# A change to a kernel

A Trainium2 kernel in raw Bass. Each change is traced through the code before it is run; then its result is given, and at the end why.

## The inputs

From the reference program:

~~~python
kernel_name = 'mk_gnn_preln_d1_gnn_r8_42dbf4'
_drawn_inputs = setup_inputs
def setup_inputs(seed: int=0):
    np.random.seed(seed)
    _w = jnp.asarray
    def _rec_inputs():
        import jax
        import jax.numpy as jnp
        _gk = jax.random.key(seed)
        x = -0.0003713 + 1 * jax.random.normal(jax.random.fold_in(_gk, 1), (12500, 128), jnp.float32)
        src = jax.random.randint(jax.random.fold_in(_gk, 2), (200000,), 0, 12500, jnp.int32)
        dst = jax.random.randint(jax.random.fold_in(_gk, 3), (200000,), 0, 12500, jnp.int32)
        _o = jnp.argsort(dst, stable=True)
        src = src[_o]
        dst = dst[_o]
        edge_weight = jax.random.uniform(jax.random.fold_in(_gk, 12), (200000,), jnp.float32, 0.0, 0.999999)
        return (x, src, dst, edge_weight)
    x, src, dst, edge_weight = _rec_inputs()
    def _L0_gnn_setup():
        import jax
        import jax.numpy as jnp
        import numpy as np
        N = 12500
        D = 128
        M = 200000
        TOPK = 16
        DECAY_LAMBDA = 1.0
        key = jax.random.key(seed)
        ks = jax.random.split(key, 7)
        scale = 1.0 / np.sqrt(D)
        return {'node_feats': jax.random.normal(ks[0], (N, D), jnp.float32), 'edge_index': jax.random.randint(ks[1], (2, M), 0, N, dtype=jnp.int64), 'edge_dt': jax.random.uniform(ks[2], (M,), jnp.float32), 'W_self': jax.random.normal(ks[3], (D, D), jnp.float32) * scale, 'W_msg': jax.random.normal(ks[4], (D, D), jnp.float32) * scale, 'W_Q': jax.random.normal(ks[5], (D, D), jnp.float32) * scale, 'W_K': jax.random.normal(ks[6], (D, D), jnp.float32) * scale}
    _L0_gnn_all = _L0_gnn_setup()
    _L0_gnn_in = {k: v for k, v in _L0_gnn_all.items() if k in ('W_self', 'W_msg', 'W_Q', 'W_K')}
    del _L0_gnn_all
    return {'x': x, 'src': src, 'dst': dst, 'edge_weight': edge_weight, 'L0_gnn_W_self': _L0_gnn_in['W_self'], 'L0_gnn_W_msg': _L0_gnn_in['W_msg'], 'L0_gnn_W_Q': _L0_gnn_in['W_Q'], 'L0_gnn_W_K': _L0_gnn_in['W_K']}
def setup_inputs(seed=0):
    import zlib
    import numpy as np
    out = dict(_drawn_inputs(seed))
    spreads = {}
    factors = {}
    for name, (base, spread) in spreads.items():
        noise = np.random.default_rng([zlib.crc32(name.encode()), seed]).standard_normal(out[name].shape)
        drawn = base * np.exp(spread * noise) if base else spread * noise
        out[name] = jnp.asarray(drawn.astype(out[name].dtype))
    for name, factor in factors.items():
        out[name] = (out[name] * factor).astype(out[name].dtype)
    return out
~~~

## The kernel

This version passes the check below. Parts that the changes do not touch are left out, as marked.

~~~python
import itertools
import concourse.bass as bass
from concourse import mybir
from contextlib import ExitStack
class Line:
    def __init__(self, sem, names):
        self.sem, self.names = sem, names
        self.done = 0
    def mark(self, ins, b, name):
        at = b * len(self.names) + self.names.index(name)
        assert at == self.done, (b, name, self.done)
        self.done += 1
        ins.then_inc(self.sem, 1)
    def at(self, b, name):
        return b * len(self.names) + self.names.index(name) + 1
    def wait(self, eng, b, name):
        if b >= 0:
            eng.wait_ge(self.sem, self.at(b, name))
def gnn_kernel(nc, x, src, dst, ew, w_self, w_msg, w_q, w_k, out):
    f32, i32, bf16, i16 = mybir.dt.float32, mybir.dt.int32, mybir.dt.bfloat16, mybir.dt.int16
    ALU, ACT, AX = mybir.AluOpType, mybir.ActivationFunctionType, mybir.AxisListType
    N, D, M = 12500, 128, 200000
    NB, B = 125, 100
    T, TP, SLOT = 18, 18, 48
    DW = 3 * SLOT + 2
    CAP = T * 128
    RUN = 1600
    NR = M // RUN
    CUT = 400
    MP = M + CAP
    ROWS = 98
    SCALE = 1.0 / D ** 0.5
    NEG = -3.0e38
    TAKEN = -3.4e38
    LEAST = -2.0e38
    TINY = 1.0e-30
    EPS = 1e-5
    GG = [4, 4, 4, 2, 4]
    GQ = [4, 4, 4, 4, 2]
    OC = [0, 6, 12, 18]
    RED = [8, 10]
    GP = [5, 5, 4, 4]
    SURE = 16
    AHEAD = 8
    CH = [16, 16, 16, 16, 16, 18]
    NCH = len(CH)
    C0 = [sum(CH[:c]) for c in range(NCH + 1)]
    RAW = 4
    NE = 7
    NI = 6
    LEAD_AT = 79
    LEAD_LESS = 34
    NM = 3
    PIECE = 4
    LEAD = 5
    CP = [1, 1, 1, 1, 1, 5]
    H = nc.dram_tensor("H_table", [N, D], f32, kind="Internal").ap()
    D16 = nc.dram_tensor("D16_table", [1, MP], i16, kind="Internal").ap()
    META = nc.dram_tensor("META_table", [4, MP], f32, kind="Internal").ap()
    ctx = ExitStack()
    with ctx:
        def sb(name, shape, dt=f32):
            return ctx.enter_context(nc.sbuf_tensor(name, shape, dt))
        def pb(name):
            return ctx.enter_context(nc.psum_tensor(name, [128, 512], f32))
        def sem(name):
            return ctx.enter_context(nc.semaphore(name))
# ... lines 68 to 76 left out
        A = sb("A", [128, 128])
        WsT = sb("WsT", [128, 128])
# ... lines 79 to 81 left out
        X = sb("X", [128, ROWS, 128])
# ... lines 83 to 95 left out
        Z = sb("Z", [128, 2 * T * 128])
# ... lines 97 to 115 left out
        MR = [sb(f"MR{q}", [128, 128]) for q in range(NM)]
        dec_ = [sb(f"dec{q}", [128, TP]) for q in range(NI)]
# ... lines 118 to 121 left out
        hT = [sb(f"hT{q}", [128, 128]) for q in range(5)]
        G3 = [sb(f"G3{q}", [128, 3, 128], bf16) for q in range(2)]
        Gr = sb("Gr", [128, 128])
        Et = [sb(f"E{q}", [128, T * 128]) for q in range(2)] + [Z[:, 0:T * 128], Z[:, T * 128:2 * T * 128]] + [
            X[:, a:a + T, :].rearrange("p t d -> p (t d)") for a in (26 - T, 26, 26 + T)]
        P = X[:, 26 + 2 * T:26 + 3 * T, :].rearrange("p t d -> p (t d)")
        junk = X[:, 26 + 3 * T:26 + 4 * T, :].rearrange("p t d -> p (t d)")
        OT = [sb(f"OT{q}", [128, T, 128], bf16) for q in range(3)]
        O = [sb(f"O{q}", [128, T * 128], bf16) for q in range(3)]
        D01 = [sb(f"D01{q}", [128, T, SLOT], bf16) for q in range(NI)]
        Dm = sb("Dm", [128, T, DW], bf16)
        DmW = Dm[:, :, :].rearrange("p t c -> p (t c)").bitcast(f32).rearrange("p (t c) -> p t c", t=T)
        srct = Z[0:NR, RUN:2 * RUN]
        dect = sb("dect", [NR, RUN])
        XL = X[0:NR, 73:98, :].rearrange("p r d -> p (r d)")
# ... lines 137 to 142 left out
        sd = [sb(f"sd{q}", [128, TP]) for q in range(2)]
        s2 = sb("s2", [128, TP, 2], bf16)
        s2w = s2[:, :, :].rearrange("p t k -> p (t k)").bitcast(f32)
        sr = sb("sr", [128, TP])
# ... lines 147 to 150 left out
        DEG = sb("DEG", [128, B])
        CNT = sb("CNT", [128, B])
# ... lines 153 to 162 left out
        V = sb("V", [128, 2])
# ... lines 164 to 167 left out
        Us = sb("Us", [128, 128])
        Os = sb("Os", [128, 128])
        ob = [sb(f"ob{q}", [128, 128]) for q in range(2)]
        def weighted(b):
            return P if b < B - 1 else junk
        hot = X[:, 16, 0:B]
# ... lines 174 to 177 left out
        FM = sb("FM", [128, 4])
# ... lines 179 to 182 left out
        FE, FOT, FO, GF, DG, FW, FP, UA, EQ, KP, CU = (X[:, k, :] for k in range(11))
        C1, C2 = X[:, 12:14, :].rearrange("p a b -> p (a b)"), X[:, 14:16, :].rearrange("p a b -> p (a b)")
        FC = 16 + 128
        pAW = pb("pAW")
        pA, pW = pAW[:, 0:128], pAW[:, 128:128 + 6 * T].rearrange("p (t i v) -> p t i v", i=3, v=2)
        pBC = pb("pBC")
        pB, pC = pBC[:, 0:128], pBC[:, 128:256]
        pG = [pb(f"pG{g}") for g in range(3)]
        pS = pb("pS")
        pHM, pL = pS[:, 160:160 + TP], pS[:, 192:192 + TP]
        pU = pb("pU")
        pO = pU[:, 128:256]
        pM = pU[:, 256:384]
        pT = pb("pT")
        def gx(g):
            return pG[g][:, :] if g < 3 else pS[:, 256:512] if g == 3 else pT[:, :]
        s_x = [sem(f"s_x{c}") for c in range(NCH)]
        s_w = sem("s_w")
        s_dst = sem("s_dst")
        s_src = sem("s_src")
        s_ew = sem("s_ew")
        s_io = sem("s_io")
        s_v = sem("s_v")
        s_a = sem("s_a")
# ... lines 207 to 219 left out
        s_er = sem("s_er")
        s_gp = [sem(f"s_gp{k}") for k in range(AHEAD)]
        s_relay = sem("s_relay")
        s_fl = sem("s_fl")
        s_fg = sem("s_fg")
        s_tick = sem("s_tick")
        SEL = ["deg", "pen", "Shm", "Sl", "Sm", "m8a", "top", "mr1", "m8b", "thr", "cnt", "Vh", "Vr", "Vm", "Vl"]
        VM = Line(sem("VM"), [f"s{g}" for g in range(5)] + ["r0", "r1", "sd", "sh", "sr", "sm", "sl", "sw", "D"])
        VW = Line(sem("VW"), SEL + ["we", "dx", "ge", "w", "rec"])
        VF = Line(sem("VF"), ["mix", "fin"])
        VA = Line(sem("VA"), ["idx", "dec", "D01"])
        VB = Line(sem("VB"), ["Gr", "Gl"])
        VO = Line(sem("VO"), ["O0", "O1", "O2"])
        PG = Line(sem("PG"), ["Gx0", "Gx1", "Gx2", "Gx3"])
        PX = Line(sem("PX"), ["Gx4"])
        PT = Line(sem("PT"), [f"T{g}" for g in range(5)])
        PM = Line(sem("PM"), ["self", "agg0", "agg1", "agg2", "agg3", "out"])
        PS_ = Line(sem("PSc"), ["Sc"])
        PW = Line(sem("PW"), ["Wx"])
        PA = Line(sem("PA"), ["mT"])
        PB = Line(sem("PB"), ["hT", "G"])
        LP = Line(sem("LP"), ["P2", "P3"])
        AC = Line(sem("AC"), ["cp"])
        AX_ = Line(sem("AX"), ["den"])
        AE = Line(sem("AE"), ["ed"])
        AT = Line(sem("AT"), [f"T{g}" for g in range(5)])
        AU = Line(sem("AU"), ["self", "U"])
        AM = Line(sem("AM"), ["P0", "P1", "P2", "P3"])
        AB = Line(sem("AB"), ["hT", "Gh", "Gm"])
# ... lines 249 to 251 left out
        def landed(eng, b, t):
            if b >= 0:
                k = t % AHEAD
                eng.wait_ge(s_gp[k], 16 * ((1 if k < 2 else 2) * b + t // AHEAD + (0 if k == 1 else 1)))
        class Once:
            def __init__(self, sm, names):
                self.sem, self.names, self.done = sm, names, 0
            def mark(self, ins, name):
                assert self.names[self.done] == name, (name, self.names[self.done])
                self.done += 1
                ins.then_inc(self.sem, 1)
            def wait(self, eng, name):
                eng.wait_ge(self.sem, self.names.index(name) + 1)
# ... lines 265 to 274 left out
        VS = Once(s_v, vn)
# ... lines 276 to 278 left out
        AS = Once(s_a, an + ["A", "WsT", "WmT", f"h{NCH - 1}", "zero2"] + [f"{k}{b}" for b in range(RAW) for k in ("rsqrt", "raw")])
        PS = Once(s_p, ["src0", "smp", "last", "rb", "A", "WsT", "WmT"])
        IO = Once(s_io, ["iota", "pidx", "boff", "boffp", "thr", "eid", "cmask"])
# ... lines 282 to 291 left out
        RUNS = [(0, 112), (112, NR)]
        R_ = slice(0, NB)
        def step(engine, fn, dmas=0):
            return ("step", engine, fn, dmas)
        def repeat(kind, steps):
            return (kind, None, steps, 0)
        def fetch(e, v):
            for k in (0, 1, 3):
                last = e.dma_start(FM[:, k:k + 1], META[k, bass.ds(v["e0"], 128)].rearrange("(p a) -> p a", a=1),
                                   allow_slow_non_contiguous=True).then_inc(s_fl, 16)
            return last
        SCORES = [
            step("SP", fetch, 3),
            step("DVE", lambda e, v: (e.tensor_copy(fidx[:, :], FM[:, 0:1]),
                                      e.tensor_tensor(fdl[:, :], FM[:, 1:2], bcol[:, :], ALU.subtract))[-1]),
# ... lines 307 to 309 left out
            step("DVE", lambda e, v: e.tensor_scalar(FOT, iota[:, :], fdl[:, 0:1], None, ALU.is_equal)),
# ... lines 311 to 313 left out
            step("DVE", lambda e, v: e.tensor_tensor_reduce(out=DG, in0=FE, in1=pB[:, 0:128], scale=1.0, scalar=0.0,
                                                            op0=ALU.mult, op1=ALU.add, accum_out=fs[:, 0:1])),
            step("DVE", lambda e, v: e.tensor_tensor(fs[:, 1:2], fs[:, 0:1], FM[:, 3:4], ALU.mult)),
            step("DVE", lambda e, v: e.tensor_scalar(DG, ident[:, :], fs[:, 1:2], None, ALU.mult)),
            step("PE", lambda e, v: e.matmul(pS[R_, 0:128], lhsT=FOT[:, R_], rhs=DG, start=True, stop=True)),
            step("DVE", lambda e, v: e.tensor_scalar(EQ[R_, :], FO[R_, :], 1.0, -NEG, ALU.subtract, ALU.mult)),
            step("DVE", lambda e, v: e.tensor_tensor(C1[R_, 16:FC], pS[R_, 0:128], EQ[R_, :], ALU.add)),
        ]
        BEST = [
# ... lines 323 to 325 left out
            step("DVE", lambda e, v: e.tensor_copy(C1[R_, 0:16], v8[R_, 0:16])),
        ]
        MIX = [
            step("DVE", lambda e, v: (e.scalar_tensor_tensor(EQ[R_, :], C1[R_, 16:FC], v8[R_, 15:16], FO[R_, :], ALU.is_equal, ALU.mult),
                                      e.tensor_scalar(KP[R_, :], C1[R_, 16:FC], v8[R_, 15:16], None, ALU.is_gt))[-1]),
            step("DVE", lambda e, v: e.tensor_tensor_scan(CU[R_, :], EQ[R_, :], EQ[R_, :], tie[R_, 0:1], ALU.add, ALU.max)),
            step("DVE", lambda e, v: e.tensor_copy(tie[R_, 0:1], CU[R_, 127:128])),
            step("DVE", lambda e, v: e.scalar_tensor_tensor(EQ[R_, :], CU[R_, :], tie[R_, 1:2], EQ[R_, :], ALU.is_le, ALU.mult)),
            step("DVE", lambda e, v: e.tensor_tensor(KP[R_, :], KP[R_, :], EQ[R_, :], ALU.add)),
            step("ACT", lambda e, v: e.activation(FW[R_, :], C1[R_, 16:FC], ACT.Exp, bias=neg[R_, :])),
            step("DVE", lambda e, v: e.scalar_tensor_tensor(FW[R_, :], FW[R_, :], rden[R_, 0:1], KP[R_, :], ALU.mult, ALU.mult)),
# ... lines 337 to 339 left out
            step("DVE", lambda e, v: e.tensor_tensor(UA[:, R_], UA[:, R_], pU[:, R_], ALU.add)),
        ]
        HEAVY = [
# ... lines 343 to 351 left out
            step("DVE", lambda e, v: e.tensor_scalar(neg[R_, :], v8[R_, 0:1], -1.0, None, ALU.mult)),
            step("ACT", lambda e, v: e.activation(ex[R_, 0:16], v8[R_, 0:16], ACT.Exp, bias=neg[R_, :])),
            step("DVE", lambda e, v: e.tensor_scalar(wk[R_, 0:16], v8[R_, 0:16], v8[R_, 15:16], None, ALU.is_equal)),
            step("DVE", lambda e, v: e.tensor_reduce(tie[R_, 1:2], wk[R_, 0:16], AX.X, ALU.add)),
            step("DVE", lambda e, v: e.tensor_reduce(den[R_, :], ex[R_, 0:16], AX.X, ALU.add)),
# ... lines 357 to 360 left out
            step("DVE", lambda e, v: e.scalar_tensor_tensor(ob[0][R_, :], pO[R_, :], 0.0, xb[0][R_, :], ALU.max, ALU.add)),
            step("SP", lambda e, v: e.dma_start(out[bass.ds(v["b"] * NB, NB), :], ob[0][R_, :]).then_inc(s_fl, 16), 1),
        ]
        FLAGS = [
            step("DVE", lambda e, v: e.tensor_scalar(hot[R_, :], CNT[R_, :], float(SURE), None, ALU.is_gt)),
            step("DVE", lambda e, v: e.scalar_tensor_tensor(hot[R_, :], DEG[R_, :], float(SLOT), hot[R_, :], ALU.is_gt, ALU.max)),
            step("PE", lambda e, v: e.matmul(pS[0:1, 0:B], lhsT=ones[R_, :], rhs=hot[R_, :], start=True, stop=True)),
            step("DVE", lambda e, v: (e.tensor_scalar(hrow[:, 0:B], pS[0:1, 0:B], 0.0, None, ALU.is_gt),
                                      e.tensor_tensor(hrow[:, B:2 * B], rbf[0:1, 1:B + 1], alf[0:1, 0:B], ALU.subtract),
                                      e.tensor_tensor(hrow[:, 2 * B:3 * B], alf[0:1, 1:B + 1], alf[0:1, 0:B], ALU.subtract))[-1]),
            step("DVE", lambda e, v: (e.tensor_scalar(hgap[:, 1:B + 1], hrow[:, 2 * B:3 * B], float((T - 1) * 128), None, ALU.is_gt),
                                      e.tensor_scalar(hnone[:, 1:B + 1], hrow[:, 2 * B:3 * B], 0.0, None, ALU.is_equal),
                                      e.memset(hgap[:, 0:1], 0.0), e.memset(hnone[:, 0:1], 0.0))[-1]),
            step("DVE", lambda e, v: e.tensor_tensor_scan(hlost[:, 0:B], hnone[:, 0:B], hgap[:, 0:B], 0.0, ALU.mult, ALU.max)),
            step("DVE", lambda e, v: e.scalar_tensor_tensor(hrow[:, 2 * B:3 * B], hrow[:, B:2 * B], float(CAP),
                                                            hrow[:, 0:B], ALU.is_gt, ALU.max)),
            step("DVE", lambda e, v: e.tensor_tensor(hrow[:, 2 * B:3 * B], hrow[:, 2 * B:3 * B], hlost[:, 0:B], ALU.max)),
            step("DVE", lambda e, v: e.tensor_reduce(hrow[:, 3 * B:3 * B + 1], hrow[:, 2 * B:3 * B], AX.X, ALU.add)),
            step("DVE", lambda e, v: (e.tensor_copy(hint[:, 0:B], hrow[:, 2 * B:3 * B]),
                                      e.tensor_copy(hint[:, B:B + 1], hrow[:, 3 * B:3 * B + 1]))[-1]),
        ]
        CLOSE = [step("SP", None)]
        def relay(eng, me):
# ... lines 384 to 386 left out
            v = {}
            def held(sm, value):
                eng.wait_ge(sm, value)
                eng.sem_inc(s_tick, 1)
            def walk(steps):
# ... lines 392 to 437 left out
        def _(eng):
            eng.dma_start(ms[:, :], src[0:T * 128].rearrange("(t e) -> t e", e=128)).then_inc(s_ms, 16)
            for p, q in RUNS:
                eng.dma_start(rawi[p:q, 1:], dst2[p:q, :]).then_inc(s_dst, 16)
            eng.dma_start(rawi[1:NR, 0:1], dst2[0:NR - 1, RUN - 1:RUN], allow_slow_non_contiguous=True).then_inc(s_dst, 16)
            def pieces(c):
                return [(0, 112, r, min(r + PIECE, C0[c + 1])) for r in range(C0[c], C0[c + 1], PIECE)] + [(112, 127, C0[c], C0[c + 1])]
            def load_rows(c):
                a, z = C0[c], C0[c + 1]
                for p, q, u, v in pieces(c):
                    eng.dma_start(X[p:q, u:v, :], xr[p:q, u:v, :]).then_inc(s_x[c], 16)
                eng.dma_start(X[127:128, a:z, :], x[tail + a:tail + z, :].rearrange("(p r) d -> p r d", p=1)).then_inc(s_x[c], 16)
# ... lines 450 to 454 left out
            def meta(b):
                q = b % NM
                PA.wait(eng, b - NM, "mT")
                r = eng.value_load(alrow[0:1, b:b + 1], min_val=0, max_val=M)
                for k in (0, 2, 3):
                    eng.dma_start(MR[q][32 * k:32 * k + T, :],
                                  META[k, bass.ds(r, CAP)].rearrange("(t e) -> t e", e=128)).then_inc(s_mr[q], 16)
            def spread(b):
                q = b % 2
                VO.wait(eng, b - 2, "O2")
                r = eng.value_load(alrow[0:1, b:b + 1], min_val=0, max_val=M)
                eng.dma_start(dB[q][:, :], D16[0:1, bass.ds(r, CAP)].to_broadcast([128, CAP])).then_inc(s_db[q], 16)
            def load_h(b):
                q = b % 2
                PB.wait(eng, b - 2, "hT")
                eng.dma_start(hb[q][0:NB, :], H[b * NB:(b + 1) * NB, :]).then_inc(s_hb[q], 16)
            def load_x(b):
                q = b % 2
                VF.wait(eng, b - 2, "fin")
                eng.dma_start(xb[q][0:NB, :], x[b * NB:(b + 1) * NB, :]).then_inc(s_xb[q], 16)
            def store(b):
                VF.wait(eng, b, "fin")
                eng.dma_start(out[b * NB:(b + 1) * NB, :], ob[b % 2][0:NB, :]).then_inc(s_st[b % 2], 16)
            VS.wait(eng, "cp")
# ... lines 479 to 528 left out
            def stored():
                eng.wait_ge(s_late, 32)
                eng.wait_ge(s_st[0], 16 * (B // 2))
                eng.wait_ge(s_st[1], 16 * (B // 2))
# ... lines 533 to 535 left out
        def _(eng):
# ... lines 537 to 545 left out
            def gather(b, t, signal):
                q = b % NE
                return eng.indirect_dma_start(
                    out=Et[q][:, t * 128:(t + 1) * 128], out_offset=None, in_=x if b < RAW else H,
                    in_offset=bass.IndirectOffsetOnAxis(ap=idx[b % NI][:, t:t + 1], axis=0)).then_inc(signal, 16)
            total = eng.alloc_register("total")
            eng.reg_mov(total, 0)
            def edges_of(b):
                r0 = eng.value_load(alrow[0:1, b:b + 1], min_val=0, max_val=M)
                r1 = eng.value_load(alrow[0:1, b + 1:b + 2], min_val=0, max_val=M)
                return eng.snap(r1 - r0, min_val=0, max_val=M)
            def in_step(b, t):
# ... lines 558 to 561 left out
                elif 1 < u < 6:
                    PM.wait(eng, a - 3, f"agg{u - 2}")
                elif u == 6:
                    AU.wait(eng, a - 3, "U")
                elif u == 7:
                    PT.wait(eng, a, "T0")
# ... lines 568 to 577 left out
                elif u == 13:
                    VM.wait(eng, a - 1, "D")
                elif u == 14:
                    PG.wait(eng, a, "Gx3")
                elif u == 15:
                    VF.wait(eng, a - 3, "fin")
            n = None
            for b in range(B):
                VA.wait(eng, b, "idx")
                in_step(b, 1)
                PM.wait(eng, b - NE, "agg3")
                if b == 2:
                    AS.wait(eng, "zero1")
                if b == RAW:
                    eng.wait_ge(s_ht, 16 * nht)
                    AS.wait(eng, "zero2")
                AC.wait(eng, b - NE, "cp")
                if b > 0:
                    for t in range(SURE, T):
# ... lines 597 to 630 left out
        def _(eng):
# ... lines 632 to 692 left out
            def norms(c):
# ... lines 694 to 704 left out
                VS.mark(eng.tensor_scalar(rows, rows, 0.0, None, ALU.max), f"h{c}")
            def run(*parts):
                parts = list(parts)
                while parts:
                    parts = [p for p in parts if next(p, "end") != "end"]
            R = slice(0, NB)
            def prep_meta(b):
                q = b % NI
                PA.wait(eng, b, "mT")
                if b > 0:
                    yield VA.mark(eng.tensor_copy(idx[q][:, :], pA[:, 0:TP]), b, "idx")
                yield VA.mark(eng.tensor_copy(dec_[q][:, :], pA[:, 96:96 + TP]), b, "dec")
                yield VA.mark(eng.tensor_tensor(D01[q][:, :, :], iota[:, 0:SLOT].unsqueeze(1).to_broadcast([128, T, SLOT]),
                                                pA[:, 64:64 + TP].unsqueeze(2).to_broadcast([128, T, SLOT]),
                                                ALU.is_equal), b, "D01")
# ... lines 720 to 765 left out
            def raw_norm(b):
                f = 1 if b else 0
                mean_ = rmean[:, b, f:]
                AS.wait(eng, f"rsqrt{b}")
                VS.mark(eng.reciprocal(rrstd[:, b, f:], rrstd[:, b, f:]), f"rrstd{b}")
                VS.wait(eng, f"rrstd{b}")
                VS.mark(eng.scalar_tensor_tensor(rnmr[:, b, f:], mean_, -1.0, rrstd[:, b, f:], ALU.mult, ALU.mult), f"rnmr{b}")
            def rest_of_g(b):
                AB.wait(eng, b, "Gh")
                VB.wait(eng, b - 1, "Gl")
                yield VB.mark(eng.tensor_tensor(Gr[R, :], pB[R, :], G3[b % 2][R, 0, :], ALU.subtract), b, "Gr")
                AB.wait(eng, b, "Gm")
                yield VB.mark(eng.tensor_tensor(G3[b % 2][R, 2, :], Gr[R, :], G3[b % 2][R, 1, :], ALU.subtract), b, "Gl")
            def nodes_of(b):
                q = b % 2
                eng.wait_ge(s_db[q], 16 * (b // 2 + 1))
                PW.wait(eng, b - 3, "Wx")
                for k in range(3):
                    yield VO.mark(eng.tensor_scalar(O[b % 3][:, OC[k] * 128:OC[k + 1] * 128], dB[q][:, OC[k] * 128:OC[k + 1] * 128],
                                                    boffp[:, b:b + 1], None, ALU.is_equal), b, f"O{k}")
            def finish(b):
                q = b % 2
                PM.wait(eng, b, "out")
                eng.wait_ge(s_xb[q], 16 * (b // 2 + 1))
                if b >= 2:
                    eng.wait_ge(s_st[q], 16 * (b // 2))
                VW.wait(eng, b, "rec")
                yield VF.mark(eng.scalar_tensor_tensor(ob[q][R, :], pM[R, :], rd[R, q:q + 1], Os[R, :], ALU.mult, ALU.add), b, "mix")
                VF.wait(eng, b, "mix")
                yield VF.mark(eng.scalar_tensor_tensor(ob[q][R, :], ob[q][R, :], 0.0, xb[q][R, :], ALU.max, ALU.add), b, "fin")
            def scores(b):
                if b < RAW:
                    AS.wait(eng, f"raw{b}")
                for g in range(5):
                    if g == 0:
                        eng.wait_ge(s_er, b + 1)
                    for t in range(max(g0[g], 0 if b == 0 else 2), min(g0[g] + GG[g], SURE)):
                        if t != 1:
                            landed(eng, b, t)
                    if g < 4:
                        PG.wait(eng, b, f"Gx{g}")
                    else:
                        PX.wait(eng, b, "Gx4")
                    c0, n = g0[g] * 128, GG[g] * 128
                    if g == 3:
                        PS_.wait(eng, b - 1, "Sc")
                    yield VM.mark(eng.tensor_tensor(junk[:, c0:c0 + n], Et[b % NE][:, c0:c0 + n], gx(g)[:, 0:n], ALU.mult), b, f"s{g}")
                t = 0
                for k in range(2):
                    n = RED[k]
                    VM.wait(eng, b, "s1" if k == 0 else "s4")
                    yield VM.mark(eng.tensor_reduce(s[:, t:t + n], junk[:, t * 128:(t + n) * 128].rearrange("p (t d) -> p t d", d=128),
                                                    AX.X, ALU.add), b, f"r{k}")
                    t += n
            def split_scores(b):
                sv = sd[b % 2]
                VM.wait(eng, b, "r1")
                yield VM.mark(eng.tensor_tensor(sv[:, :], s[:, :], dec_[b % NI][:, :], ALU.mult), b, "sd")
                VM.wait(eng, b, "sd")
                yield VM.mark(eng.tensor_copy(s2[:, :, 1], sv[:, :]), b, "sh")
                VM.wait(eng, b, "sh")
                yield VM.mark(eng.tensor_tensor(sr[:, :], sv[:, :], s2[:, :, 1], ALU.subtract), b, "sr")
                VM.wait(eng, b, "sr")
                yield VM.mark(eng.tensor_copy(s2[:, :, 0], sr[:, :]), b, "sm")
                VM.wait(eng, b, "sm")
                yield VM.mark(eng.tensor_tensor(pL, sr[:, :], s2[:, :, 0], ALU.subtract), b, "sl")
                yield VM.mark(eng.tensor_copy(pHM, s2w), b, "sw")
            def spread_scores(b):
                PS_.wait(eng, b - 1, "Sc")
                VM.wait(eng, b, "sw")
                eng.tensor_tensor(DmW[:, :, 0:SLOT], D01[b % NI][:, :, :],
                                  pHM.unsqueeze(2).to_broadcast([128, T, SLOT]), ALU.mult)
                yield
                yield VM.mark(eng.tensor_tensor(Dm[:, :, 2 * SLOT:3 * SLOT], D01[b % NI][:, :, :],
                                                pL.unsqueeze(2).to_broadcast([128, T, SLOT]), ALU.mult), b, "D")
            def choose(b):
                def sel(name, ins):
                    VW.mark(ins, b, name)
                def after(name):
                    VW.wait(eng, b, name)
                PS_.wait(eng, b, "Sc")
                yield sel("deg", eng.tensor_copy(DEG[R, b:b + 1], pS[R, 3 * SLOT:3 * SLOT + 1]))
                after("deg")
                yield sel("pen", eng.tensor_scalar(pen[R, :], iota[R, 0:SLOT], DEG[R, b:b + 1], NEG, ALU.is_ge, ALU.mult))
                after("pen")
                yield sel("Shm", eng.tensor_reduce(S2[R, :], pS[R, 0:2 * SLOT].rearrange("p (j i) -> p j i", i=2), AX.X, ALU.add))
                after("Shm")
                yield sel("Sl", eng.tensor_tensor(over[R, :], pS[R, 2 * SLOT:3 * SLOT], S2[R, :], ALU.add))
                after("Sl")
                yield sel("Sm", eng.tensor_tensor(Sm[R, :], over[R, :], pen[R, :], ALU.add))
                after("Sm")
                yield sel("m8a", eng.max(v8[R, 0:8], Sm[R, :]))
                after("m8a")
                yield sel("top", eng.tensor_scalar(V[R, 0:1], v8[R, 0:1], -1.0, None, ALU.mult))
                yield sel("mr1", eng.match_replace(S2[R, :], v8[R, 0:8], Sm[R, :], TAKEN))
                after("mr1")
                yield sel("m8b", eng.max(v8[R, 8:16], S2[R, :]))
                after("m8b")
                yield sel("thr", eng.tensor_scalar(V[R, 1:2], v8[R, 15:16], LEAST, TINY, ALU.max, ALU.subtract))
                after("thr")
                yield sel("cnt", eng.tensor_scalar(over[R, :], Sm[R, :], V[R, 1:2], 0.0, ALU.is_ge, ALU.add,
                                                   accum_out=CNT[R, b:b + 1]))
                after("thr")
                yield sel("Vh", eng.tensor_copy(V3[R, 0, :], V[R, :]))
                after("Vh")
                yield sel("Vr", eng.tensor_tensor(Vr[R, :], V[R, :], V3[R, 0, :], ALU.subtract))
                after("Vr")
                yield sel("Vm", eng.tensor_copy(V3[R, 1, :], Vr[R, :]))
                after("Vm")
                yield sel("Vl", eng.tensor_tensor(V3[R, 2, :], Vr[R, :], V3[R, 1, :], ALU.subtract))
            def weights(b):
                eng.wait_ge(PW.sem, PW.at(b, "Wx"))
                yield VW.mark(eng.tensor_reduce(we[:, :, :], pW.rearrange("p t i v -> p t v i"), AX.X, ALU.add), b, "we")
                VW.wait(eng, b, "we")
                yield VW.mark(eng.tensor_tensor(dx[:, :], sd[b % 2][:, :], we[:, :, 0], ALU.add), b, "dx")
                yield VW.mark(eng.tensor_tensor(ge[:, :], sd[b % 2][:, :], we[:, :, 1], ALU.is_ge), b, "ge")
                VW.wait(eng, b, "ge")
                eng.wait_ge(AE.sem, AE.at(b, "ed"))
                AM.wait(eng, b - 1, "P3")
                yield VW.mark(eng.tensor_tensor(w[:, :], ge[:, :], ed[:, :], ALU.mult), b, "w")
                eng.wait_ge(AX_.sem, AX_.at(b, "den"))
                yield VW.mark(eng.reciprocal(rd[R, b % 2:b % 2 + 1], den[R, :]), b, "rec")
            def then(*parts):
                for p in parts:
                    yield from p
            def some(b, part):
                return part(b) if 0 <= b < B else iter(())
            raw_var(0)
            raw_norm(0)
            run(nodes_of(0))
            run(rest_of_g(0))
            raw_var(1)
            run(nodes_of(1))
            raw_norm(1)
            run(rest_of_g(1))
            walk, general = relay(eng, "DVE")
            for b in range(B + 2):
                picks = some(b - 1, choose)
                if b < B:
                    AC.wait(eng, b - 1, "cp")
                now = then(some(b, scores), some(b, split_scores))
                if b == B - 1:
                    run(itertools.islice(now, 3), picks)
                    run(some(b - 1, weights))
                    run(some(b - 2, finish))
                elif b < B:
                    for _ in range(3):
                        next(now)
                run(now, picks, some(b + LEAD, prep_meta))
                run(some(b, spread_scores))
                later_g = some(b + 2, rest_of_g)
                next(later_g, None)
                if b == B:
                    eng.sem_inc(s_relay, 1)
                    walk(FLAGS[:2])
                if b != B - 1:
                    run(some(b - 1, weights))
                if b == B:
                    c = b - 1
                    VW.wait(eng, c, "w")
                    for g in (2, 3):
                        for t in range(p0[g], p0[g] + GP[g]):
                            last = eng.tensor_scalar(weighted(c)[:, t * 128:t * 128 + NB], OT[c % 3][:, t, 0:NB], w[:, t:t + 1], None, ALU.mult)
                        LP.mark(last, 0, f"P{g}")
                    run(some(b - 2, finish))
# ... lines 931 to 940 left out
        def _(eng):
            def put(row, tile):
                for p, q in RUNS:
                    eng.dma_start(META[row, 0:M].rearrange("(p r) -> p r", r=RUN)[p:q, :], tile[p:q, :]).then_inc(s_mt, 16)
# ... lines 945 to 964 left out
            def root(c):
                a, z = C0[c], C0[c + 1]
                VS.wait(eng, f"var{c}")
                AS.mark(eng.activation(rstd[:, a:z], var[:, a:z], ACT.Sqrt, bias=epsc[:, :], scale=1.0 / D), f"sq{c}")
            def apply(c):
                VS.wait(eng, f"nmr{c}")
                for r in range(C0[c] + CP[c], C0[c + 1]):
                    last = eng.activation(X[:, r, :], X[:, r, :], ACT.Relu, bias=nmr[:, r:r + 1], scale=rstd[:, r:r + 1])
                AS.mark(last, f"h{c}")
            def clear(buffers, name):
                for q in buffers:
                    last = eng.activation(Et[q][:, 16 * 128:], zc[:, 0:1].to_broadcast([128, (T - 16) * 128]), ACT.Copy)
                AS.mark(last, name)
# ... lines 978 to 995 left out
            def raw_root(b):
                f = 1 if b else 0
                VS.wait(eng, f"rvar{b}")
                AS.mark(eng.activation(rrstd[:, b, f:], rvar[:, b, f:], ACT.Sqrt, bias=epsc[:, :], scale=1.0 / D), f"rsqrt{b}")
            def raw_apply(b):
                f = 1 if b else 0
                VS.wait(eng, f"rnmr{b}")
                for t in range(f, T):
                    rows = Et[b][:, t * 128:(t + 1) * 128]
                    last = eng.activation(rows, rows, ACT.Relu, bias=rnmr[:, b, t:t + 1], scale=rrstd[:, b, t:t + 1])
                AS.mark(last, f"raw{b}")
            def turn(b):
                PM.wait(eng, b - 5, "out")
                eng.wait_ge(PB.sem, PB.at(b, "hT"))
                AB.mark(eng.activation(hT[b % 5][:, 0:NB], pC[:, 0:NB], ACT.Copy), b, "hT")
            def split(b):
                q = b % 2
                eng.wait_ge(PB.sem, PB.at(b, "G"))
                PG.wait(eng, b - 2, "Gx3")
                PX.wait(eng, b - 2, "Gx4")
                AB.mark(eng.activation(G3[q][0:NB, 0, :], pB[0:NB, :], ACT.Copy), b, "Gh")
            def split_rest(b):
                VB.wait(eng, b, "Gr")
                AB.mark(eng.activation(G3[b % 2][0:NB, 1, :], Gr[0:NB, :], ACT.Copy), b, "Gm")
            def turned_nodes(b, g):
                eng.wait_ge(PT.sem, PT.at(b, f"T{g}"))
                AT.mark(eng.activation(OT[b % 3][:, q0[g]:q0[g] + GQ[g], :].rearrange("p t n -> p (t n)"),
                                       pT[:, 0:GQ[g] * 128], ACT.Copy), b, f"T{g}")
            def share(b):
                for t in range(SURE - AHEAD, SURE):
                    landed(eng, b - 1, t)
                eng.wait_ge(s_er, b)
                PM.wait(eng, b - NE, "agg3")
                at = eng.value_load(cprow[0:1, b:b + 1], min_val=0, max_val=(T - 1) * 128)
                AC.mark(eng.activation(Et[b % NE][:, 0:128], Et[(b - 1) % NE][:, bass.ds(at, 128)], ACT.Copy), b - 1, "cp")
            VS.wait(eng, "cp")
            def mixed(b):
                PM.wait(eng, b, "agg3")
                AU.mark(eng.activation(Os[0:NB, :], pO[0:NB, :], ACT.Copy), b, "self")
                AU.mark(eng.activation(Us[:, 0:NB], pU[:, 0:NB], ACT.Copy), b, "U")
            def best(b):
                eng.wait_ge(VW.sem, VW.at(b, "m8b"))
                AX_.mark(eng.activation(ex[0:NB, 0:16], v8[0:NB, :], ACT.Exp, bias=V[0:NB, 0:1], accum_out=den[0:NB, :]), b, "den")
            def above(b):
                eng.wait_ge(VW.sem, VW.at(b, "dx"))
                AE.mark(eng.activation(ed[:, :], dx[:, :], ACT.Exp), b, "ed")
            def shares_of(c, g):
                for t in range(p0[g], p0[g] + GP[g]):
                    last = eng.activation(weighted(c)[:, t * 128:t * 128 + NB], OT[c % 3][:, t, 0:NB], ACT.Copy, scale=w[:, t:t + 1])
                AM.mark(last, c, f"P{g}")
            raw_root(0)
# ... lines 1047 to 1061 left out
            for b in range(B + 2):
# ... lines 1063 to 1083 left out
                if 0 <= c < B:
                    above(c)
                    VW.wait(eng, c, "w")
                    if c < B - 1:
                        PM.wait(eng, c - 1, "agg3")
                for g in range(4):
                    if 0 <= c < B and (c < B - 1 or g < 2):
# ... lines 1091 to 1099 left out
        def _(eng):
# ... lines 1101 to 1113 left out
            def prep_a(b):
                q = b % NM
                eng.wait_ge(s_mr[q], 48 * (b // NM + 1))
                VA.wait(eng, b - 1, "D01")
                PA.mark(eng.transpose(pA, MR[q][:, :], ident[:, :]), b, "mT")
            def turn(b):
                q = b % 2
                eng.wait_ge(s_hb[q], 16 * (b // 2 + 1))
                VB.wait(eng, b - 1, "Gr")
                PB.mark(eng.transpose(pC[:, 0:NB], hb[q][0:NB, :], ident[0:NB, 0:NB]), b, "hT")
            def project(b):
                AB.wait(eng, b, "hT")
                PB.mark(eng.matmul(pB[0:NB, :], lhsT=hT[b % 5][:, 0:NB], rhs=A[:, :], start=True, stop=True), b, "G")
            def expand(b, g):
                for k in range(GG[g]):
                    t = g0[g] + k
                    for i in range(3):
                        last = eng.matmul(gx(g)[:, k * 128:(k + 1) * 128], lhsT=O[b % 3][0:NB, t * 128:(t + 1) * 128],
                                          rhs=G3[b % 2][0:NB, i, :], start=(i == 0), stop=(i == 2))
                return last
            def turn_nodes(b, g):
                if g == 0:
                    VM.wait(eng, b - 1, "s4")
                else:
                    AT.wait(eng, b, f"T{g - 1}")
                for k in range(GQ[g]):
                    t = q0[g] + k
                    last = eng.matmul(pT[:, k * 128:(k + 1) * 128], lhsT=O[b % 3][0:NB, t * 128:(t + 1) * 128],
                                      rhs=identb[0:NB, :], start=True, stop=True)
                PT.mark(last, b, f"T{g}")
            def output(d):
                AU.wait(eng, d, "U")
                PM.mark(eng.matmul(pM[0:NB, :], lhsT=Us[:, 0:NB], rhs=WmT[:, :], start=True, stop=True), d, "out")
            def gather_weights(b):
                VW.wait(eng, b, "Vl")
                VW.wait(eng, b - 1, "we")
                for t in range(T):
                    last = eng.matmul(pW[:, t, :, :].rearrange("p i v -> p (i v)"), lhsT=O[b % 3][0:NB, t * 128:(t + 1) * 128],
                                      rhs=V3[0:NB, :, :].rearrange("p i v -> p (i v)"), start=True, stop=True)
                PW.mark(last, b, "Wx")
            def aggregate(d):
                VF.wait(eng, d - 1, "fin")
                PM.mark(eng.matmul(pO[0:NB, :], lhsT=hT[d % 5][:, 0:NB], rhs=WsT[:, :], start=True, stop=True), d, "self")
                for k, g in enumerate((0, 1, 2, 3) if d < B - 1 else (2, 0, 3, 1)):
                    if d < B - 1 or g < 2:
                        AM.wait(eng, d, f"P{g}")
                    else:
                        LP.wait(eng, 0, f"P{g}")
                    for t in range(p0[g], p0[g] + GP[g]):
                        last = eng.matmul(pU[:, 0:NB], lhsT=Et[d % NE][:, t * 128:(t + 1) * 128], rhs=weighted(d)[:, t * 128:t * 128 + NB],
                                          start=(k == 0 and t == p0[g]), stop=(k == 3 and t == p0[g] + GP[g] - 1))
                    PM.mark(last, d, f"agg{k}")
            def scatter_scores(b):
                VM.wait(eng, b, "D")
                for t in range(T):
                    last = eng.matmul(pS[:, 0:3 * SLOT + 1], lhsT=OT[b % 3][:, t, :], rhs=Dm[:, t, 0:3 * SLOT + 1], start=(t == 0), stop=(t == T - 1))
                PS_.mark(last, b, "Sc")
            VA.wait(eng, 0, "idx")
            for b in range(LEAD):
                prep_a(b)
            eng.wait_ge(s_w, 64)
            PS.mark(eng.matmul(pB, lhsT=wts[:, 0, :], rhs=wts[:, 1, :], start=True, stop=True), "A")
            PS.mark(eng.transpose(pG[2][:, 0:128], wts[:, 2, :], ident[:, :]), "WsT")
            PS.mark(eng.transpose(pT[:, 0:128], wts[:, 3, :], ident[:, :]), "WmT")
            AS.wait(eng, "WmT")
# ... lines 1179 to 1192 left out
            for b in range(B + 2):
# ... lines 1194 to 1206 left out
                if d >= 0:
                    output(d)
                if b + 1 < B:
                    turn_nodes(b + 1, 2)
                    PG.mark(expand(b + 1, 2), b + 1, "Gx2")
                    turn_nodes(b + 1, 3)
                if 0 <= c < B:
                    gather_weights(c)
                if b == B - 1:
                    aggregate(c)
                if b + 1 < B:
                    turn_nodes(b + 1, 4)
                if b < B:
                    VM.wait(eng, b, "D")
                    if b + 1 < B:
                        PG.mark(expand(b + 1, 3), b + 1, "Gx3")
                    scatter_scores(b)
                if b + LEAD + 1 < B:
                    VW.wait(eng, c, "we")
                    prep_a(b + LEAD + 1)
                if b + 1 < B:
                    AT.wait(eng, b + 1, "T4")
                    PX.mark(expand(b + 1, 4), b + 1, "Gx4")
                if b == B:
                    walk(FLAGS)
                if 0 <= c < B and b != B - 1:
                    aggregate(c)
            general()
_INS = ["x", "src", "dst", "edge_weight", "L0_gnn_W_self", "L0_gnn_W_msg", "L0_gnn_W_Q", "L0_gnn_W_K"]
def kernel(**inputs):
# ... lines 1237 to 1242 left out
    for name in _INS:
        a = _np.ascontiguousarray(inputs[name])
        arrays[f"in_{name}"] = a
        args.append(nc.dram_tensor(f"in_{name}", a.shape, _mybir.dt.from_np(a.dtype), kind="ExternalInput").ap())
    args.append(nc.dram_tensor("out_0", (12500, 128), _mybir.dt.float32, kind="ExternalOutput").ap())
# ... lines 1248 to 1251 left out
~~~

## The check

Each version is built for the chip and then run in the instruction-level simulator with its race detector on. The run must end, and the outputs must be finite and agree with the reference within bounds. A version can fail by a data race, a semaphore race, a deadlock, NaN or inf, wrong values, a read of memory that it has not written, or a refusal by the build. The simulator fills memory that was never written with NaN and refuses most reads of bytes that still belong to an earlier tile.

## Change 1, to the kernel above

~~~diff
--- before.py
+++ after.py
@@ -54,6 +54,7 @@
     PIECE = 4
     LEAD = 5
     CP = [1, 1, 1, 1, 1, 5]
+    EARLY = 12
     H = nc.dram_tensor("H_table", [N, D], f32, kind="Internal").ap()
     D16 = nc.dram_tensor("D16_table", [1, MP], i16, kind="Internal").ap()
     META = nc.dram_tensor("META_table", [4, MP], f32, kind="Internal").ap()
@@ -226,6 +227,7 @@
         SEL = ["deg", "pen", "Shm", "Sl", "Sm", "m8a", "top", "mr1", "m8b", "thr", "cnt", "Vh", "Vr", "Vm", "Vl"]
         VM = Line(sem("VM"), [f"s{g}" for g in range(5)] + ["r0", "r1", "sd", "sh", "sr", "sm", "sl", "sw", "D"])
         VW = Line(sem("VW"), SEL + ["we", "dx", "ge", "w", "rec"])
+        VE = Line(sem("VE"), ["r", "sd", "sh", "sr", "sm", "sl", "sw", "D"])
         VF = Line(sem("VF"), ["mix", "fin"])
         VA = Line(sem("VA"), ["idx", "dec", "D01"])
         VB = Line(sem("VB"), ["Gr", "Gl"])
@@ -810,6 +812,8 @@
                     if g == 3:
                         PS_.wait(eng, b - 1, "Sc")
                     yield VM.mark(eng.tensor_tensor(junk[:, c0:c0 + n], Et[b % NE][:, c0:c0 + n], gx(g)[:, 0:n], ALU.mult), b, f"s{g}")
+                if b == B - 1:
+                    return
                 t = 0
                 for k in range(2):
                     n = RED[k]
@@ -838,6 +842,56 @@
                 yield
                 yield VM.mark(eng.tensor_tensor(Dm[:, :, 2 * SLOT:3 * SLOT], D01[b % NI][:, :, :],
                                                 pL.unsqueeze(2).to_broadcast([128, T, SLOT]), ALU.mult), b, "D")
+            def last_early(b):
+                a = slice(0, EARLY)
+                sv = sd[b % 2]
+                VM.wait(eng, b, "s2")
+                yield VE.mark(eng.tensor_reduce(s[:, a], junk[:, 0:EARLY * 128].rearrange("p (t d) -> p t d", d=128), AX.X, ALU.add), 0, "r")
+                VE.wait(eng, 0, "r")
+                yield VE.mark(eng.tensor_tensor(sv[:, a], s[:, a], dec_[b % NI][:, a], ALU.mult), 0, "sd")
+                VE.wait(eng, 0, "sd")
+                yield VE.mark(eng.tensor_copy(s2[:, a, 1], sv[:, a]), 0, "sh")
+                VE.wait(eng, 0, "sh")
+                yield VE.mark(eng.tensor_tensor(sr[:, a], sv[:, a], s2[:, a, 1], ALU.subtract), 0, "sr")
+                VE.wait(eng, 0, "sr")
+                yield VE.mark(eng.tensor_copy(s2[:, a, 0], sr[:, a]), 0, "sm")
+                VE.wait(eng, 0, "sm")
+                yield VE.mark(eng.tensor_tensor(pL[:, a], sr[:, a], s2[:, a, 0], ALU.subtract), 0, "sl")
+                yield VE.mark(eng.tensor_copy(pHM[:, a], s2w[:, a]), 0, "sw")
+                PS_.wait(eng, b - 1, "Sc")
+                VE.wait(eng, 0, "sw")
+                eng.tensor_tensor(DmW[:, a, 0:SLOT], D01[b % NI][:, a, :],
+                                  pHM[:, a].unsqueeze(2).to_broadcast([128, EARLY, SLOT]), ALU.mult)
+                yield
+                yield VE.mark(eng.tensor_tensor(Dm[:, a, 2 * SLOT:3 * SLOT], D01[b % NI][:, a, :],
+                                                pL[:, a].unsqueeze(2).to_broadcast([128, EARLY, SLOT]), ALU.mult), 0, "D")
+            def last_late(b):
+                z = slice(EARLY, T)
+                n = T - EARLY
+                sv = sd[b % 2]
+                t = EARLY
+                for k, m in enumerate((2, 4)):
+                    VM.wait(eng, b, "s4")
+                    yield VM.mark(eng.tensor_reduce(s[:, t:t + m], junk[:, t * 128:(t + m) * 128].rearrange("p (t d) -> p t d", d=128),
+                                                    AX.X, ALU.add), b, f"r{k}")
+                    t += m
+                VM.wait(eng, b, "r1")
+                yield VM.mark(eng.tensor_tensor(sv[:, z], s[:, z], dec_[b % NI][:, z], ALU.mult), b, "sd")
+                VM.wait(eng, b, "sd")
+                yield VM.mark(eng.tensor_copy(s2[:, z, 1], sv[:, z]), b, "sh")
+                VM.wait(eng, b, "sh")
+                yield VM.mark(eng.tensor_tensor(sr[:, z], sv[:, z], s2[:, z, 1], ALU.subtract), b, "sr")
+                VM.wait(eng, b, "sr")
+                yield VM.mark(eng.tensor_copy(s2[:, z, 0], sr[:, z]), b, "sm")
+                VM.wait(eng, b, "sm")
+                yield VM.mark(eng.tensor_tensor(pL[:, z], sr[:, z], s2[:, z, 0], ALU.subtract), b, "sl")
+                yield VM.mark(eng.tensor_copy(pHM[:, z], s2w[:, z]), b, "sw")
+                VM.wait(eng, b, "sw")
+                eng.tensor_tensor(DmW[:, z, 0:SLOT], D01[b % NI][:, z, :],
+                                  pHM[:, z].unsqueeze(2).to_broadcast([128, n, SLOT]), ALU.mult)
+                yield
+                yield VM.mark(eng.tensor_tensor(Dm[:, z, 2 * SLOT:3 * SLOT], D01[b % NI][:, z, :],
+                                                pL[:, z].unsqueeze(2).to_broadcast([128, n, SLOT]), ALU.mult), b, "D")
             def choose(b):
                 def sel(name, ins):
                     VW.mark(ins, b, name)
@@ -903,16 +957,18 @@
                 picks = some(b - 1, choose)
                 if b < B:
                     AC.wait(eng, b - 1, "cp")
-                now = then(some(b, scores), some(b, split_scores))
+                now = then(some(b, scores), some(b, split_scores if b < B - 1 else last_late))
                 if b == B - 1:
                     run(itertools.islice(now, 3), picks)
                     run(some(b - 1, weights))
+                    run(last_early(b))
                     run(some(b - 2, finish))
                 elif b < B:
                     for _ in range(3):
                         next(now)
                 run(now, picks, some(b + LEAD, prep_meta))
-                run(some(b, spread_scores))
+                if b < B - 1:
+                    run(some(b, spread_scores))
                 later_g = some(b + 2, rest_of_g)
                 next(later_g, None)
                 if b == B:
@@ -1151,10 +1207,14 @@
                     last = eng.matmul(pW[:, t, :, :].rearrange("p i v -> p (i v)"), lhsT=O[b % 3][0:NB, t * 128:(t + 1) * 128],
                                       rhs=V3[0:NB, :, :].rearrange("p i v -> p (i v)"), start=True, stop=True)
                 PW.mark(last, b, "Wx")
-            def aggregate(d):
-                VF.wait(eng, d - 1, "fin")
-                PM.mark(eng.matmul(pO[0:NB, :], lhsT=hT[d % 5][:, 0:NB], rhs=WsT[:, :], start=True, stop=True), d, "self")
-                for k, g in enumerate((0, 1, 2, 3) if d < B - 1 else (2, 0, 3, 1)):
+            def aggregate(d, part=slice(0, 4)):
+                if part.start == 0:
+                    if d < B - 1:
+                        VF.wait(eng, d - 1, "fin")
+                    else:
+                        AU.wait(eng, d - 1, "U")
+                    PM.mark(eng.matmul(pO[0:NB, :], lhsT=hT[d % 5][:, 0:NB], rhs=WsT[:, :], start=True, stop=True), d, "self")
+                for k, g in list(enumerate((0, 1, 2, 3) if d < B - 1 else (2, 0, 3, 1)))[part]:
                     if d < B - 1 or g < 2:
                         AM.wait(eng, d, f"P{g}")
                     else:
@@ -1164,8 +1224,11 @@
                                           start=(k == 0 and t == p0[g]), stop=(k == 3 and t == p0[g] + GP[g] - 1))
                     PM.mark(last, d, f"agg{k}")
             def scatter_scores(b):
-                VM.wait(eng, b, "D")
+                if b == B - 1:
+                    VE.wait(eng, 0, "D")
                 for t in range(T):
+                    if t == (0 if b < B - 1 else EARLY):
+                        VM.wait(eng, b, "D")
                     last = eng.matmul(pS[:, 0:3 * SLOT + 1], lhsT=OT[b % 3][:, t, :], rhs=Dm[:, t, 0:3 * SLOT + 1], start=(t == 0), stop=(t == T - 1))
                 PS_.mark(last, b, "Sc")
             VA.wait(eng, 0, "idx")
@@ -1213,14 +1276,16 @@
                 if 0 <= c < B:
                     gather_weights(c)
                 if b == B - 1:
-                    aggregate(c)
+                    aggregate(c, slice(0, 2))
                 if b + 1 < B:
                     turn_nodes(b + 1, 4)
                 if b < B:
-                    VM.wait(eng, b, "D")
                     if b + 1 < B:
+                        VM.wait(eng, b, "D")
                         PG.mark(expand(b + 1, 3), b + 1, "Gx3")
                     scatter_scores(b)
+                if b == B - 1:
+                    aggregate(c, slice(2, 4))
                 if b + LEAD + 1 < B:
                     VW.wait(eng, c, "we")
                     prep_a(b + LEAD + 1)
~~~

### Trace

1. Hunks in order.
- `EARLY = 12` is a new constant.
- `VE` is a new semaphore line with eight names.
- `scores` returns after s4 when b = B-1 = 99.
- `last_early` and `last_late` write `s`, `sd[1]`, `s2`, `sr`, `pL`, `pHM` and `Dm` for tiles 0..11 and 12..17. `pL` and `pHM` lie in the `pS` bank.
- The DVE loop runs `last_early(99)` between `weights(98)` and `finish(97)`, and drops `spread_scores(99)`.
- `aggregate` gains `part`. For d = 99 its wait `VF fin(98)` becomes `AU U(98)`.
- `scatter_scores(99)` waits `VE D` for tiles 0..11 and `VM D` from tile 12.
- In PE iteration 99, `aggregate(98)` is split around `scatter_scores(99)`, and `VM D` is no longer waited on ahead of the scatter.

2. Line bookkeeping. VE marks run r, sd, sh, sr, sm, sl, sw, D with b = 0, which matches the name list. VM for b = 99 marks s0..s4, then r0, r1 and sd..sw, D from `last_late`. That is 14 marks in list order, so neither assert fires. `islice(now, 3)` yields s0, s1, s2 and takes no fourth. `last_early` then waits s2, and tiles 0..11 are exactly GG[0..2] = 4+4+4. Late tiles 12..17 are reduced as 2+4 = 6 = T-EARLY.

3. First write before read. `s2w[:, a]` views s2 pairs as f32. sh fills index 1 and sm fills index 0 for tiles 0..11, and sm is waited on before sw. The late half fills 12..17. `Dm` column 144 is not touched by the new code, and neither was it by the old. Every column of `Dm` read for tile t < 12 is written before `VE D`, and the rest before `VM D`. Nothing unwritten appears here.

4. Is `Dm` overwritten while scatter(98) reads it? `last_early` has `PS_.wait(eng, b - 1, "Sc")` before its first Dm write. `choose(98)`, already drained, also waits that Sc, so the earlier sl and sw writes into the bank are past scatter(98) as well. Closed.

5. Deadlock in iteration 99? PE: gather_weights(98) needs Vl(98), issued before `weights(98)`. aggregate(98) part 0..1 needs fin(97), which DVE issues after `last_early`. `last_early` needs only s2 and Sc(98), both available by then. scatter(99) needs `VM D(99)`; the DVE path to it needs Gx3(99) and Gx4(99) from PE iteration 98, plus the landed gathers. agg2 and agg3 of 98 then follow. ACT's printed shares of 98 need w(98) and agg3(97) only. No printed cycle.

6. Does the split accumulation in `pU` survive? Scatter(99) runs between agg1(98) and agg2(98) but in the `pS` bank. `start=True` clears bits only in its own bank, so the partial sum in the `pU` bank keeps its bits. Values hold.

7. Who else uses the `pS` bank while tiles 0..11 of scatter(99) write it? PE waits `VE D`, then writes `pS[:, 0:145]` for t = 0..11. After VE D, DVE issues finish(97), then s3(99), which reads `gx(3) = pS[:, 256:512]`. Later it issues sl, writing `pL[:, 12:18]`, sw, writing `pHM[:, 12:18]`, and the two late spreads, which read them. All are in the same 2 KiB bank on all four quadrants. Before the change, `VM.wait(eng, b, "D")` put every one of these ahead of the first scatter matmul.

8. Could another wait order them? aggregate(98) part 0 waits `VF fin(97)`, and DVE issues fin(97) before s3(99). The AM P0 and P1 waits of 98 depend on w(98), again before s3. `VM D(99)` is waited on only at t = 12. In the other direction, s3 waits `PS_ Sc(98)`, and neither sl nor sw of `last_late` waits on PE's scatter(99). Nothing orders the first twelve matmuls against s3, sl, sw or the late spreads. The columns are disjoint, so the numbers would be right. But the Trainium skill's PSUM page says any TensorE write and VectorE access in one bank × quadrant at once collide, disjoint columns included, and asks for guarding by bank.

9. Is overlap likely in time? PE spends the self matmul and ten agg matmuls after P1(98), while DVE works through s3, s4, two reductions and six small steps. The PE start falls in or near that chain. An exact overlap is not computable here, yet the missing order is independent of it.

10. Now `AU.wait(eng, d - 1, "U")` for d = 99. DVE at b = 100 marks LP P2 and P3, then runs `finish(98)`, whose mix reads `pM` and `Os`. PE's self matmul of 99 writes `pO` in the same bank after U(98) alone. So mix(98) reading `pM` and the aggregate(99) writes to `pO` and `pU` are unordered in bank `pU`.

11. Does the lost wait also expose bytes? `mixed(99)` on ACT waits `PM agg3(99)` and writes `Os`. agg3(99) rests on U(98), LP P2, LP P3, and AM P0, P1 of 99. All of those DVE sources precede mix(98), which is issued after LP P3. The old `VF fin(98)` was the printed line placing mix(98) before the overwrite of `Os`. `output(99)` similarly writes `pM` after `AU U(99)`, with mix(98) as its earlier reader. The walk of FLAGS before aggregate(99) depends on `FLAGS[:2]`, also ahead of finish(98). Lines 1063-1083, 1091-1099 and 1194-1206 are left out and might hold a VF wait; relay is partly left out too. No printed line restores the order.

12. Remaining places. `hT[99 % 5]`, `V3`, `we`, `sd[0]` against `sd[1]` and the P/junk choice keep their orders. The w(99) write still waits AM P3(98). `pHM[:, a]` writes f32, legal for PSUM. The new multiplies take one PSUM input each, with D01 in SBUF, and `sl` reads only SBUF. Closed.

13. Weighing. No build refusal, deadlock or wrong value shows. The earliest fault is the `pS` bank shared by scatter(99) tiles 0..11 and DVE's s3/sl/sw/late spreads, missing an order on every schedule. Behind it stands the `pU` bank, `Os` and `pM` exposure from the dropped fin(98) wait. The forecast is a data race, a PSUM bank conflict first; the doubt is whether the detector judges banks and whether unseen waits cover the second.

Verdict before the run: it fails with a data race (chance of passing: 14 in 100).

### Result

The version failed with a data race.

~~~text
PsumBankConflict: PSUM bank conflict (core 0): PE WRITE(pS) and the earlier DVE READ(pS) both use PSUM bank 5, partitions 0-31, and nothing orders them: the earlier instruction is DVE instruction #4772 and engine PE is only synchronized with DVE instructions through #4771.
Prior Instruction I-27184 : DVE TensorTensor wait:S[PSc]>=99 out=[dt.float32@X_set+11776:[[12544, 128], [1, 256]]] in=[dt.float32@E1_set+1536:[[2304, 128], [1, 256]], dt.float32@pS_set+256:[[512, 128], [1, 256]]] op=AluOpType.mult  update:S[VM]++1
Current Instruction I-50378 :  PE Matmult wait:S[VE]>=8 out=[dt.float32@pS_set:[[512, 128], [1, 145]]] in=[dt.bfloat16@Dm_set:[[2628, 128], [1, 145]], dt.bfloat16@OT0_set:[[2304, 128], [1, 128]]] start_tensor_calc=True stop_tensor_calc=False tile_size=(128, 128) tile_position=(0, 0) 
~~~

## Trying a fix

Steps 7 and 8 found it: DVE #4772 is s3(99), reading pS from column 256; PE, at VE>=8, knows only #4771. PE needs s3; late sl, sw and spreads must leave pS. Step 10's pU slip needs mix(98) before aggregate(99).

~~~diff
--- before.py
+++ after.py
@@ -885,12 +885,10 @@
                 yield VM.mark(eng.tensor_copy(s2[:, z, 0], sr[:, z]), b, "sm")
                 VM.wait(eng, b, "sm")
-                yield VM.mark(eng.tensor_tensor(pL[:, z], sr[:, z], s2[:, z, 0], ALU.subtract), b, "sl")
-                yield VM.mark(eng.tensor_copy(pHM[:, z], s2w[:, z]), b, "sw")
-                VM.wait(eng, b, "sw")
-                eng.tensor_tensor(DmW[:, z, 0:SLOT], D01[b % NI][:, z, :],
-                                  pHM[:, z].unsqueeze(2).to_broadcast([128, n, SLOT]), ALU.mult)
-                yield
+                yield VM.mark(eng.tensor_tensor(sr[:, z], sr[:, z], s2[:, z, 0], ALU.subtract), b, "sl")
+                VM.wait(eng, b, "sl")
+                yield VM.mark(eng.tensor_tensor(DmW[:, z, 0:SLOT], D01[b % NI][:, z, :],
+                                                s2w[:, z].unsqueeze(2).to_broadcast([128, n, SLOT]), ALU.mult), b, "sw")
                 yield VM.mark(eng.tensor_tensor(Dm[:, z, 2 * SLOT:3 * SLOT], D01[b % NI][:, z, :],
-                                                pL[:, z].unsqueeze(2).to_broadcast([128, n, SLOT]), ALU.mult), b, "D")
+                                                sr[:, z].unsqueeze(2).to_broadcast([128, n, SLOT]), ALU.mult), b, "D")
             def choose(b):
                 def sel(name, ins):
@@ -1213,5 +1211,5 @@
                         VF.wait(eng, d - 1, "fin")
                     else:
-                        AU.wait(eng, d - 1, "U")
+                        VF.wait(eng, d - 1, "mix")
                     PM.mark(eng.matmul(pO[0:NB, :], lhsT=hT[d % 5][:, 0:NB], rhs=WsT[:, :], start=True, stop=True), d, "self")
                 for k, g in list(enumerate((0, 1, 2, 3) if d < B - 1 else (2, 0, 3, 1)))[part]:
@@ -1227,4 +1225,5 @@
                 if b == B - 1:
                     VE.wait(eng, 0, "D")
+                    VM.wait(eng, b, "s3")
                 for t in range(T):
                     if t == (0 if b < B - 1 else EARLY):
~~~

The s3 wait puts the last read of gx(3) before the first twelve matmuls. The late half then stays in SBUF, in sr and s2w, so DVE leaves the pS bank alone until Sc(99). The VM line keeps fourteen marks, the first spread taking sw. Waiting for mix(98) orders its pM and Os reads; output(98) already waits for U(98). No tile is added. The remaining risk is a left-out wait closing a cycle around the split aggregate(98). Chance of passing: 83 in 100.

The patched version passed the check.

The pass confirms the s3 order and the late half in SBUF together. The pass does not prove the mix wait alone, since no message reported the `pU` bank; the patched version was not run on a chip. The patch cures the fault and gives up the overlap of the first twelve matmuls with s3(99), and of aggregate(99) with mix(98). "must leave pS" is too strong: ordering those accesses against the twelve matmuls would serve too.

## Why change 1 failed

The deciding rule is in the message and in the Trainium skill's PSUM page: two engines in one bank and quadrant must be ordered, whatever the columns. Before the change, `VM.wait(eng, b, "D")` ahead of the first scatter matmul put `s3`, `sl`, `sw` and the spreads of block 99 first. By that page a chip would be harmed whenever the accesses coincide: `PSUM_COLLISION`, mostly wrong data for a reader such as `s3`, and a mostly dropped write for the late `sl` or `sw`. Whether they coincide here was not measured.

The trace in hindsight. The forecast before the run was right. Steps 7 and 8 decided it. Step 9 is false in "the self matmul and ten agg matmuls after P1(98)": the self matmul waits only fin(97), five matmuls follow P0, and five follow P1. The finding did not rest on it. The result settles the doubt whether the detector judges banks: the columns of the reported pair are disjoint.

The second suspected fault, steps 10 and 11, did not show in the message, and left-out lines bear on it. In the patched version the printed wait on mix(98) orders its reads of `pM` and `Os` before aggregate(99), and so before `mixed(99)` and `output(99)`. The `fin` that follows mix touches no PSUM.

To carry over. When a wait is split so that part of a PSUM-writing group starts earlier, list each access by another engine to the same bank and quadrants, disjoint columns included, that the old wait covered. Check that some order still holds for each, and where none does, add one or move the access to another bank, another quadrant or SBUF.
